# A change to a kernel

A Trainium2 kernel in raw Bass. Each change is traced through the code before it is run; then its result is given, and at the end why.

## The inputs

The reference program's inputs, by name, type and shape:

~~~text
x: float32 [4, 512, 256]
cond_1024: float32 [4, 256]
L0_cond_adaln_mamba_w: float32 [256, 768]
L0_cond_adaln_mamba_b: float32 [768]
L0_cond_adaln_mlp_w: float32 [256, 768]
L0_cond_adaln_mlp_b: float32 [768]
L0_cond_mlp_w1: float32 [256, 512]
L0_cond_mlp_w2: float32 [256, 512]
L0_cond_mlp_w3: float32 [512, 256]
L0_cond_fwd_in_w: float32 [256, 1024]
L0_cond_fwd_xproj_w: float32 [512, 640]
L0_cond_fwd_dt_bias: float32 [512]
L0_cond_fwd_A_log: float32 [512, 64]
L0_cond_fwd_D: float32 [512]
L0_cond_fwd_out_w: float32 [512, 256]
L0_cond_bwd_in_w: float32 [256, 1024]
L0_cond_bwd_xproj_w: float32 [512, 640]
L0_cond_bwd_dt_bias: float32 [512]
L0_cond_bwd_A_log: float32 [512, 64]
L0_cond_bwd_D: float32 [512]
L0_cond_bwd_out_w: float32 [512, 256]
L1_cond_mat_qkv_w: float32 [768, 256]
L1_cond_q_bias: float32 [256]
L1_cond_v_bias: float32 [256]
L1_cond_scale_mul: float32 [1, 16, 1, 1]
L1_cond_proj_w: float32 [256, 256]
L1_cond_proj_b: float32 [256]
L1_cond_ada_w: float32 [1536, 256]
L1_cond_ada_b: float32 [1536]
L1_cond_fc1_w: float32 [1024, 256]
L1_cond_fc1_b: float32 [1024]
L1_cond_fc2_w: float32 [256, 1024]
L1_cond_fc2_b: float32 [256]
~~~

## The kernel

This version passes the check below. Parts that the changes do not touch are left out, as marked.

~~~python
from contextlib import ExitStack
import concourse.bass as bass
from concourse import mybir
F32 = mybir.dt.float32
BF16 = mybir.dt.bfloat16
ALU = mybir.AluOpType
ACT = mybir.ActivationFunctionType
AX = mybir.AxisListType
P = 128
B = 4
L = 512
D = 256
DI = 512
NS = 64
HID = 512
FF = 1024
H = 16
HD = D // H
TT = L // P
KD = D // P
KI = DI // P
KH = HID // P
KF = FF // P
LANE = 32
HG = P // LANE
NG = H // HG
STEPS = TT * NG
UNITS = TT * H
LEAD = 31
LEAD_BANKS = 6
S_BANKS = 3
T_BANKS = HG
S_STEP = 3
PERIODS = UNITS // HG
S_PERIODS = (UNITS - LEAD) // S_STEP
Q_MAX_PERIOD = {HG * g - 2: g for g in range(1, NG)}
LANES_PERIOD = {HG * (g + 1) + 1: g for g in range(NG - 1)}
TURN_PERIODS = sorted(list(Q_MAX_PERIOD) + list(LANES_PERIOD)) + [PERIODS]
PAIR = 2
PAIRS = KI // PAIR
ROWS = 4
TURNS = NS // ROWS
HALF = ROWS // 2
SLOTS = 2
STATES = 3
DIAGS = 4
PRODUCT_AT = (3, 8, 13, 18, 24, 26, 28, 36, 41)
GROUP = 8
GROUPS = NS // GROUP
PITCH = P + 1
BATCH_ROWS = 2 * NS
TILE_CREDIT = SLOTS * KI
SUM_CREDIT = STATES * KI
WEIGH_CREDIT = HALF * PAIRS + 1
LN_BANK = 6
O_BANK = 4
O_LOW_BANK = 2
O_LOW_PERIOD = 12
Y_TURN_AT = (56, 57, 58, 59)
Y_COPY_AT = (57, 58, 59, 60)
PROJECT_AT = (60, 61, 62, 63)
V_BANK = 2
OUT_BANK = 4
FC1_BANKS = (4, 5, 0, 1, 2, 3, 6, 7)
FC1_TURN_AT = {0: 2, 2: 3}
KEEP = 2
MLP_BANKS = ((4, 5), (0, 1), (2, 3), (6, 7))
MLP_TURN_AT = {0: 2, 1: 3}
OUT_GATE_AT = (10, 22, 50, 58)
QK_BANK = 4
TURN_BANK = 6
LATE_TURN_AT = {1: 1, 4: 2, 7: 3}
INFLOW_BANKS = 2
GUEST_BANK = 2
SUM_LAG = 2 * KI + 2
DT_CAP = 30.0
IN_AT = (0, 1, 2, 4, 6, 8, 9, 10, 12, 13, 14, 15, 17, 18, 19, 20)
SKIP_AT = (3, 5, 7, 11)
TANH_AT = (4, 6, 10, 12, 15, 17, 20, 22)
TANH_REST_AT = (5, 7, 11, 13, 16, 18, 20, 23)
C_AT = (21, 22, 23, 24)
C_COPY_AT = 26
C_COPY_REST_AT = 27
DT_AT = ((26, 27, 28, 29), (32, 33, 34, 35), (36, 37, 38, 39), (40, 41, 42, 43))
DT_CAP_AT = (30, 36, 40, 44)
DT_CAP_REST_AT = (31, 37, 41, 45)
DT_EXP_AT = (32, 38, 42, 46)
DT_LOG_AT = (33, 39, 43, 47)
DT_READY_AT = (33, 39, 43, 47)
DT_READY_REST_AT = (34, 39, 43, 48)
DTX_AT = (34, 40, 44, 48)
B_TOK_AT = 30
B_COPY_AT = 31
DTX_TURN_AT = (49, 50, 52, 53)
DTX_COPY_AT = (51, 52, 54, 55)
AHEAD_STATS_AT = (2, 3, 8, 9)
AHEAD_AGGR_AT = 14
AHEAD_VAR_AT = 16
AHEAD_POWER_AT = 17
AHEAD_NORM_AT = (19, 23, 27, 31)
AHEAD_TURN_AT = (57, 58)
AHEAD_SHIFT_AT = (59, 60)
EPS_MAMBA = 1e-5
EPS_LN = 1e-6
EPS_NORM = 1e-12
MAX_SCALE_MUL = 4.605170185988092
SHIFT, SCALE = 0, 1
GATE_MAMBA, GATE_MLP, GAMMA1, GAMMA2 = range(4)
Q_BIAS, V_BIAS, PROJ_B, FC2_B = range(4)
INPUTS = {
# ... lines 111 to 132 left out
def build(nc, inp, out):
    ctx = ExitStack()
    with ctx:
        def sb(name, shape, dtype=F32):
            return ctx.enter_context(nc.sbuf_tensor(name, shape, dtype))
        def sem(name):
            return ctx.enter_context(nc.semaphore(name))
# ... lines 140 to 168 left out
        x_in = sb("x_in", [P, TT, D])
# ... lines 170 to 182 left out
        x_ssm, x_mlp = [part[:, 2 * i:2 * i + 2, :].rearrange("p r l -> p (r l)").rearrange("p (t d) -> p t d", d=D) for i in range(2)]
        x_att = x_ssm
        x_out = x_mlp
# ... lines 186 to 194 left out
        c_spill = nc.dram_tensor("c_spill", [2 * B, TURNS, 2, HALF * L], F32).ap()
        gate_spill = nc.dram_tensor("gate_spill", [B, 4 * D], F32).ap()
# ... lines 197 to 206 left out
        diag_ring = nc.dram_tensor("diag_ring", [2 * GROUP, P * PITCH], F32).ap()
# ... lines 208 to 228 left out
        o_t = state[:, 2:2 + KD, :]
# ... lines 230 to 232 left out
        banks = [ctx.enter_context(nc.psum_tensor(f"bank{i}", [P, 512], F32))[:] for i in range(8)]
# ... lines 234 to 274 left out
        ln_ready = sem("ln_ready")
# ... lines 276 to 352 left out
        neg_ready = sem("neg_ready")
        q_max_turned = sem("q_max_turned")
        q_max_ready = sem("q_max_ready")
        scores_t_mm = sem("scores_t_mm")
        probs_t_ready = sem("probs_t_ready")
        pv_mm = sem("pv_mm")
        lanes_ready = sem("lanes_ready")
        lanes_turned = sem("lanes_turned")
        sum_inv_ready = sem("sum_inv_ready")
        o_ready = sem("o_ready")
        o_turned = sem("o_turned")
        o_t_low = sem("o_t_low")
        o_t_high = sem("o_t_high")
        pads_zero = sem("pads_zero")
        fc1_mm = sem("fc1_mm")
        fc1_ready = sem("fc1_ready")
        SSM = ["dt_b", "a_log", "d_skip", "out_w"]
        REST = ["w3", "qkv_w", "row_b", "scale_mul", "proj_w", "fc1_b"]
        home = dict(cond=cond[:], mod_b=mod_b[:], gate_w=gate_w, dt_b=dt_b[:], a_log=a_log[:],
                    d_skip=d_skip[:], out_w=out_w[:], w3=w3[:], qkv_w=qkv_w[:], row_b=row_b[:], scale_mul=scale_mul[:],
                    proj_w=proj_w[:], fc1_b=fc1_b[:])
        ROW_INPUTS = ("row_b", "scale_mul")
        def load(eng, name, signal):
            src = inp[name].partition_broadcast(P) if name in ROW_INPUTS else inp[name]
            if name == "scale_mul":
                src = inp[name][0, :].partition_broadcast(P)
            eng.dma_start(home[name], src).then_inc(signal, 16)
        RES = 4
        x_of = [x_in, x_ssm, x_mlp, x_att, x_out]
        x_rows = inp["x"].rearrange("b (t p) d -> b p t d", p=P)
        out_rows = out.rearrange("b (t p) d -> b p t d", p=P)
        def lead_last(bank):
            return max(u for u in range(LEAD) if u % LEAD_BANKS == bank)
        def score_slot(u):
            n = u - LEAD
            return n + sum(p < n // S_STEP for p in TURN_PERIODS)
        def turn_slot(p):
            return min(p + 1, S_PERIODS) * S_STEP + TURN_PERIODS.index(p)
        def score_bank(u):
            return banks[u % LEAD_BANKS] if u < LEAD else banks[ring_bank(score_slot(u))]
        def ring_bank(slot):
            return (slot + 1) % S_BANKS
        def turn_bank(p):
            return banks[ring_bank(turn_slot(p))]
        def t_bank(v):
            return S_BANKS + (v + T_BANKS - 1) % T_BANKS
        def t_head(v):
            return (LEAD + v // HG * S_STEP + 2 + v % HG) % HG
        block = ctx.enter_context(nc.Block())
        @block.sync
        def _(sp):
# ... lines 404 to 406 left out
            def load_mod(i, signal):
                sp.dma_start(mod_w[:, :, i, :, :], inp["mod_w"][:, :, i, :, :]).then_inc(signal, 16)
            load(sp, "mod_b", mod_first_loaded)
            load_mod(0, mod_first_loaded)
            def load_in(d, kc):
                sp.dma_start(in_w[:, kc, :], inp["in_w"][d][:, kc, :]).then_inc(in_loaded, 16)
            def load_xproj(d, kc):
                sp.dma_start(xproj_w[:, kc, :], inp["xproj_w"][d][:, kc, :]).then_inc(xproj_loaded, 16)
            def load_fc1(kc):
                sp.dma_start(fc1_w[:, kc, :], inp["fc1_w"][:, kc, :]).then_inc(fc1_loaded, 16)
            def load_w12(w):
                sp.dma_start(w12[:, w, :, :], inp["w12"][:, w, :, :]).then_inc(w12_loaded, 16)
            def spill(n):
                sp.wait_ge(c_t_ready, n + 1)
                sp.dma_start(c_spill[n:n + 1].rearrange("a m h (j l) -> (a m h j) l", l=L), c_t).then_inc(c_spilled, 16)
            def load_gate_next(b):
                sp.dma_start(gate_next[:], gate_spill[b:b + 1, GATE_MAMBA * D:(GATE_MAMBA + 1) * D].rearrange("b d -> (b d)")
                             .partition_broadcast(P)).then_inc(gate_next_loaded, 16)
            def spread_rows(b, r):
                n, m, half = b * 2 + r // NS, r % NS // ROWS, r % ROWS // HALF
                sp.wait_ge(weighed, (b * BATCH_ROWS + r - HALF) * PAIRS + WEIGH_CREDIT)
                sp.dma_start(c_rows[:, half, :, :].rearrange("p j l -> p (j l)"),
                             c_spill[n:n + 1, m, half, :].partition_broadcast(P)).then_inc(c_loaded[half], 16)
            load_mod(1, mod_loaded)
            def scatter_diag(n, g):
                at = n * GROUPS + g
                sp.wait_ge(b_tok_ready, n + 1)
                if at > 1:
                    sp.wait_ge(diag_loaded[0], 16 * HALF * (at - 1))
                    sp.wait_ge(diag_loaded[1], 16 * HALF * (at - 1))
                slots = slice(at % 2 * GROUP, (at % 2 + 1) * GROUP)
                sp.dma_start(diag_cells[:, slots, 0], b_tok[:, n % 2, TT - 1, g * GROUP:(g + 1) * GROUP],
                             allow_slow_non_contiguous=True).then_inc(diag_scattered, 16)
            def load_diag(row):
                sp.wait_ge(diag_scattered, 16 * (row // GROUP + 1))
                if row >= DIAGS:
                    sp.wait_ge(inflow_turned, (row - HALF) * KI + TILE_CREDIT)
                slot, at = row % DIAGS, row % (2 * GROUP)
                sp.dma_start(b_diag[:, slot:slot + HALF, :], diag_squares[:, at:at + HALF, :]).then_inc(diag_loaded[slot // HALF], 16)
# ... lines 446 to 471 left out
            def batch(b, last):
                for r in range(0, BATCH_ROWS, HALF):
# ... lines 474 to 485 left out
                    if d == 0 and at == 2:
                        if b == 0:
                            sp.wait_ge(gate_spilled, 16)
                            load_gate_next(0)
                        sp.dma_start(x_in[:], x_rows[b]).then_inc(x_loaded, 16)
                    if d == 1 and at == 46:
                        sp.dma_start(gate[:].rearrange("p g d -> p (g d)"),
# ... lines 493 to 526 left out
                sp.wait_ge(out_ready, (b + 1) * TT)
                sp.dma_start(out_rows[b], x_out[:]).then_inc(out_stored, 16)
            for b in range(B):
                batch(b, b == B - 1)
# ... lines 531 to 544 left out
            def prepare(n, d, s):
                if s in DTX_AT:
                    k = DTX_AT.index(s)
                    pool.wait_ge(dt_ready, n * KI + k + 1)
                    pool.tensor_tensor(dtx[:, k, :], dt[:, d, k, :], xs[:, k, :], ALU.mult).then_inc(dtx_ready, 1)
            def look_ahead(b, s):
                if s == AHEAD_VAR_AT:
                    pool.wait_ge(ahead_aggr, (b + 1) * TT)
                    pool.tensor_scalar(var_eps[:], mean_var[:, :, 1], EPS_MAMBA, None, ALU.add).then_inc(ahead_var, 1)
                if s == AHEAD_POWER_AT:
                    pool.wait_ge(ahead_var, b + 1)
                    pool.tensor_tensor(rstd[:], var_eps[:], minus_half[:].to_broadcast([P, TT]), ALU.pow).then_inc(ahead_power, 1)
                if s in AHEAD_NORM_AT:
                    t = AHEAD_NORM_AT.index(s)
                    pool.wait_ge(ahead_power, b + 1)
                    pool.tensor_scalar(x_norm[:, t, :], x_ahead[:, t, :], mean_var[:, t, 0:1], rstd[:, t:t + 1],
                                       ALU.subtract, ALU.mult).then_inc(ahead_norm, 1)
            def gate_out(i):
                pool.wait_ge(gate_next_loaded, 16)
                part_w = out_w[:, i // 2, i % 2 * PAIR:(i % 2 + 1) * PAIR, :]
                pool.tensor_tensor(part_w, part_w, gate_next[:].unsqueeze(1).to_broadcast([P, PAIR, D]),
                                   ALU.mult).then_inc(out_w_gated, 1)
            def gate_next_out(b):
                pool.wait_ge(gate_next_loaded, (b + 1) * 16)
                pool.wait_ge(out_w_loaded, b * 16)
                all_w = out_w[:].rearrange("p a k d -> p (a k) d")
                pool.tensor_tensor(all_w, all_w, gate_next[:].unsqueeze(1).to_broadcast([P, 2 * KI, D]),
                                   ALU.mult).then_inc(out_w_gated, 1)
            def weigh(b, r):
                pool.wait_ge(c_loaded[r % ROWS // HALF], (b * 2 * TURNS + r // ROWS + 1) * 16)
                c_row = c_rows[:, r % ROWS // HALF, r % HALF, :].unsqueeze(1)
                state_row = state_slots[r % STATES]
                if r < BATCH_ROWS - 2:
                    pool.wait_ge(scanned, (b * BATCH_ROWS + r + 1) * KI + TILE_CREDIT)
                    pool.tensor_tensor(state_row, state_row, c_row.to_broadcast([P, KI, L]), ALU.mult).then_inc(weighed, PAIRS)
                    return
                for h in range(PAIRS if r < BATCH_ROWS - 1 else PAIRS - 1):
                    pair = state_row[:, h * PAIR:(h + 1) * PAIR, :]
                    pool.wait_ge(scanned, (b * BATCH_ROWS + r) * KI + (h + 1) * PAIR + TILE_CREDIT)
                    pool.tensor_tensor(pair, pair, c_row.to_broadcast([P, PAIR, L]), ALU.mult).then_inc(weighed, 1)
# ... lines 585 to 640 left out
        def _(act):
# ... lines 642 to 645 left out
            def ln(b, i):
                n = (b * 3 + i - 1) * TT
                if b == 0 and i == 1:
                    act.wait_ge(mod_ready, 4)
                def shift(t):
                    act.wait_ge(ln_turned, n + t + 1)
                    for f in range(KD):
                        act.activation(h_t[:, f, t * P:(t + 1) * P], banks[LN_BANK + t % 2][:, f * P:(f + 1) * P], ACT.Identity,
                                       bias=mod[:, i, SHIFT, f, b:b + 1], scale=mod[:, i, SCALE, f, b:b + 1]).then_inc(ln_ready, 1)
                def root(t):
                    act.wait_ge(ln_aggr, n + t + 1)
                    act.activation(std[:, t:t + 1], mean_var[:, t, 1:2], ACT.Sqrt, bias=eps_of).then_inc(ln_std, 1)
                def copy_rows(t):
                    if i == 3:
                        act.activation(x_att[:, t, :], banks[t][:, 0:D], ACT.Copy).then_inc(res_copied, 1)
                eps_of = eps[:, 0:1] if i == 1 else eps[:, 1:2]
                if i == 2:
                    for t in range(TT):
                        root(t)
                        if t:
                            shift(t - 1)
                    shift(TT - 1)
                    return
                root(0)
                root(1)
                shift(0)
                shift(1)
                root(2)
                copy_rows(0)
                root(3)
                copy_rows(1)
                for t in (2, 3):
                    shift(t)
                    copy_rows(t)
            def prepare(n, d, s):
# ... lines 681 to 698 left out
                if s == B_COPY_AT:
                    act.wait_ge(b_tok_mm, n + 1)
                    act.activation(b_tok[:, d, :, :], guest[0].rearrange("p (t c) -> p t c", c=P)[:, :, 0:NS],
                                   ACT.Copy).then_inc(b_tok_ready, 1)
                if s in DTX_COPY_AT:
                    k = DTX_COPY_AT.index(s)
                    act.wait_ge(dtx_turned, n * KI + k + 1)
                    act.activation(dtx_tok[:, d, :, k * P:(k + 1) * P], guest[k % 2].rearrange("p (t c) -> p t c", c=P),
                                   ACT.Copy).then_inc(dtx_tok_ready, 1)
            def look_ahead(b, s):
                if s == AHEAD_SHIFT_AT[1]:
                    act.wait_ge(ahead_turned, (b + 1) * KD)
                    act.wait_ge(mod_half, 1)
                    act.activation(h_ssm[:, 1, :], guest[0], ACT.Identity, bias=mod[:, 0, SHIFT, 1, b:b + 1],
                                   scale=mod[:, 0, SCALE, 1, b:b + 1]).then_inc(h_high_ready, 1)
            def feed_scan(b, r):
# ... lines 715 to 722 left out
                for t in range(TT - 1):
                    last_tok = act.activation(inflow_tok[:, r % SLOTS, t, :], dtx_tok[:, d, t, :], ACT.Copy,
                                              scale=b_tok[:, d, t, s:s + 1])
                if s in PRODUCT_AT:
                    last_tok = act.activation(last_block[:, r % SLOTS, :], dtx_tok[:, d, TT - 1, :], ACT.Copy,
                                              scale=b_tok[:, d, TT - 1, s:s + 1])
                last_tok.then_inc(inflow_tok_ready, 1)
# ... lines 730 to 745 left out
            def batch(b, last):
                for r in range(BATCH_ROWS):
# ... lines 748 to 756 left out
                    if d == 1 and s in Y_COPY_AT:
                        k = Y_COPY_AT.index(s)
                        act.wait_ge(y_low_turned, b * KI + k + 1)
                        act.activation(y_chan[0][:, k, :], guest[k % 2], ACT.Copy).then_inc(y_low_ready, 1)
                act.preload_act_table_set("sqrt_and_others")
                for t in range(TT):
                    act.wait_ge(y_turned, b * TT + t + 1)
                    act.activation(y_chan[1][:, :, t * P:(t + 1) * P], banks[KI + t].rearrange("p (k c) -> p k c", c=P),
                                   ACT.Copy).then_inc(y_high_ready, 1)
                ln(b, 1)
                for m in range(KH):
# ... lines 768 to 770 left out
                def root(t):
                    act.wait_ge(norm_sq_ready, b * TT + t + 1)
                    act.activation(norm[:, t, :], norm_sq[:, t, :], ACT.Sqrt).then_inc(norm_ready, 1)
                for t in range(TT):
                    act.wait_ge(q_ready, b * TT + t + 1)
                    act.activation(qk[:, t, D:2 * D], banks[QK_BANK + t % 2][:, D:2 * D], ACT.Copy)
                    act.activation(qk_sq[:, t, D:2 * D], banks[QK_BANK + t % 2][:, D:2 * D], ACT.Square).then_inc(k_ready, 1)
                    act.activation(qk_sq[:, t, 0:D], qk[:, t, 0:D], ACT.Square).then_inc(sq_ready, 1)
# ... lines 779 to 782 left out
                for i in range(2):
                    act.wait_ge(v_mm, b * TT + 2 * i + 2)
                    act.activation(v_ones[:, 2 * i:2 * i + 2, :, 0:HD],
                                   banks[V_BANK + i].rearrange("p (t h e) -> p t h e", t=2, e=HD), ACT.Copy).then_inc(v_ready, 1)
                for i in range(1, 2 * NG):
                    g = i // 2
                    act.wait_ge(qk_turned, b * 2 * NG + i + 1)
                    to = k_t[:, g, :] if i % 2 else q_t[:, g, :]
                    act.activation(to, banks[TURN_BANK + i % 2], ACT.Copy).then_inc(qk_t_ready, 1)
                def lanes(g):
                    act.wait_ge(pv_mm, (b * NG + g + 1) * TT)
                    act.activation(o_lanes[:, g, :], banks[7], ACT.Copy).then_inc(lanes_ready, 1)
                act.wait_ge(q_max_turned, b * NG + 1)
                act.activation(q_t[:, 0, :], banks[7], ACT.Copy).then_inc(q_max_ready, 1)
                for v in range(UNITS):
                    g, at = v // STEPS, v % STEPS
                    act.wait_ge(scores_t_mm, b * UNITS + v + 1)
                    if v >= len(probs_t):
                        act.wait_ge(pv_mm, b * NG * TT + (v - len(probs_t)) // HG + 1)
                    act.activation(probs_t[v % len(probs_t)], banks[t_bank(v)], ACT.Exp,
                                   scale=-1.0).then_inc(probs_t_ready, 1)
                    if g and at == HG - 1:
                        lanes(g - 1)
                lanes(NG - 1)
                act.preload_act_table_set("sqrt_and_others")
                act.wait_ge(o_turned, (b + 1) * 2)
                act.activation(o_t[:, 1, 0:L // 2], banks[O_BANK + 1][:, 0:L // 2], ACT.Copy).then_inc(o_t_high, 1)
                ln(b, 3)
                for m in range(KF):
                    act.wait_ge(fc1_mm, b * KF + m + 1)
                    act.activation(gelu_h[:, m, :], banks[FC1_BANKS[m]], ACT.Gelu, bias=fc1_b[:, m:m + 1]).then_inc(fc1_ready, 1)
                if not last:
                    act.preload_act_table_set("exp_and_others")
                    feed_scan(b + 1, 0)
                    feed_scan(b + 1, 1)
            for b in range(B):
                batch(b, b == B - 1)
        @block.tensor
        def _(pe):
# ... lines 822 to 826 left out
            def modulate(i):
                c = cond if i < 2 else silu_cond
                for w in range(2):
                    for f in range(KD):
                        at = (w * KD + f) * B
                        for kc in range(KD):
                            last = pe.matmul(banks[KI + i][:, at:at + B], mod_w[:, kc, i, w, f * P:(f + 1) * P], c[:, kc, :],
                                             start=(kc == 0), stop=(kc == KD - 1))
                last.then_inc(mod_mm, 1)
            def gates(h):
                c = silu_cond if h else cond
                for kc in range(KD):
                    last = pe.matmul(banks[KI + h][0:B, :], c[:, kc, :],
                                     gate_w[:, kc, 2 * h:2 * h + 2, :].rearrange("p g d -> p (g d)"),
                                     start=(kc == 0), stop=(kc == KD - 1))
                last.then_inc(gate_mm, 1)
            def ln_turn(b, i, t):
                n = (b * 3 + i - 1) * TT + t
                pe.wait_ge(ln_norm, n + 1)
                if t > 1:
                    pe.wait_ge(ln_ready, (n - 1) * KD)
                for f in range(KD):
                    last = pe.transpose(banks[LN_BANK + t % 2][:, f * P:(f + 1) * P], x_norm[:, t, f * P:(f + 1) * P], ident[:])
                last.then_inc(ln_turned, 1)
            def ln_wait(b, i, t):
                pe.wait_ge(ln_ready, ((b * 3 + i - 1) * TT + t + 1) * KD)
            def ln(b, i):
                for t in range(TT):
                    ln_turn(b, i, t)
                    for _ in range(KEEP):
                        pe.matmul(banks[O_BANK][:, 0:D], ident[:], qkv_w[:, 0, 0:D], start=True, stop=True)
                ln_wait(b, i, TT - 1)
            def halves(to, lhs, rhs, h, start, stop):
                out = None
                for half in h:
                    c = slice(half * L // 2, (half + 1) * L // 2)
                    out = pe.matmul(to[:, c], lhs, rhs[:, c], start=start and half == 0, stop=stop, skip_group_check=True)
                return out
            def prepare(n, d, s, h=(0, 1), first=False):
# ... lines 866 to 929 left out
            def look_ahead(b, s, n):
                if s in AHEAD_TURN_AT:
                    f = AHEAD_TURN_AT.index(s)
                    if f == 0:
                        pe.wait_ge(ahead_norm, (b + 1) * TT)
                        if n is not None:
                            pe.wait_ge(dtx_tok_ready, (n + 1) * KI)
                    for t in range(TT):
                        last = pe.transpose(guest[1 - f][:, t * P:(t + 1) * P], x_norm[:, t, f * P:(f + 1) * P], ident[:])
                    last.then_inc(ahead_turned, 1)
            def turn_inflow(b, r, k):
# ... lines 941 to 945 left out
                pe.wait_ge(scanned, row * KI + k - INFLOW_BANKS + 1 + TILE_CREDIT)
                to = banks[k % INFLOW_BANKS]
                if r % NS in PRODUCT_AT:
                    for t in range(TT):
                        tile = inflow_tok[:, r % SLOTS, t, :] if t < TT - 1 else last_block[:, r % SLOTS, :]
                        last = pe.transpose(to[:, t * P:(t + 1) * P], tile[:, k * P:(k + 1) * P], ident[:])
                    last.then_inc(inflow_turned, 1)
                    return
                for t in range(TT - 1):
                    pe.transpose(to[:, t * P:(t + 1) * P], inflow_tok[:, r % SLOTS, t, k * P:(k + 1) * P], ident[:])
                pe.matmul(to[:, (TT - 1) * P:TT * P], dtx_tok[:, d, TT - 1, k * P:(k + 1) * P],
                          b_diag[:, r % DIAGS, :], start=True, stop=True).then_inc(inflow_turned, 1)
            def sum_up(b, r, k):
# ... lines 959 to 974 left out
                last.then_inc(summed, 1)
            def skip_term(d, k, half):
                for t in (2 * half, 2 * half + 1):
                    last = pe.matmul(banks[KI + t][:, k * P:(k + 1) * P], xs[:, k, t * P:(t + 1) * P], d_diag[:, d, k, :],
                                     start=False, stop=True, skip_group_check=True)
                if half:
                    last.then_inc(skip_summed, 1)
            def scan_row(b, r, last):
# ... lines 983 to 1004 left out
            def turn_low(b, k):
                if k < 2:
                    pe.wait_ge(dtx_tok_ready, (b * 2 + (2 if b == B - 1 else 3)) * KI)
                else:
                    pe.wait_ge(y_low_ready, b * KI + k - 1)
                for t in range(TT):
                    last = pe.transpose(guest[k % 2][:, t * P:(t + 1) * P], y_tok[:, 0, t, k * P:(k + 1) * P], ident[:])
                last.then_inc(y_low_turned, 1)
            def project_low(b, t, k):
                if t == PAIR and k == 0:
                    pe.wait_ge(out_w_gated, len(OUT_GATE_AT) + b)
                pe.wait_ge(y_low_ready, b * KI + max(k, t) + 1)
                pe.matmul(banks[t][:, 0:D], y_chan[0][:, k, t * P:(t + 1) * P], out_w[:, 0, k, :], start=(k == 0), stop=False)
            def project(d, t, tiles=range(KI)):
                for k in tiles:
                    last = pe.matmul(banks[t][:, 0:D], y_chan[d][:, k, t * P:(t + 1) * P], out_w[:, d, k, :],
                                     start=(d == 0 and k == 0), stop=(d == 1 and k == KI - 1))
                if d == 1:
                    last.then_inc(res_mm, 1)
            def turn_high(b, t):
                pe.wait_ge(y_ready, (b * 2 + 1) * TT + t + 1)
                for k in range(KI):
                    last = pe.transpose(banks[KI + t][:, k * P:(k + 1) * P], y_tok[:, 1, t, k * P:(k + 1) * P], ident[:])
                last.then_inc(y_turned, 1)
            def add_rows(t):
                pe.matmul(banks[t][:, 0:D], ident[:], x_mlp[:, t, :], start=True, stop=False)
            def project_heads(t, f):
                last = pe.matmul(banks[t][:, 0:D], o_t[:, f, t * P:(t + 1) * P], proj_g[:, f, :], start=False, stop=(f == KD - 1))
                if f == KD - 1:
                    last.then_inc(res_mm, 1)
            def turn_o(f, to):
                for t in range(TT):
                    last = pe.transpose(to[:, t * P:(t + 1) * P], o_rows[:, t, f * P:(f + 1) * P], ident[:])
                last.then_inc(o_turned, 1)
            pe.wait_ge(mod_first_loaded, 32)
            modulate(0)
            pe.wait_ge(mod_loaded, 32)
            modulate(1)
            for at in range(NS):
                look_ahead(0, at, None)
            modulate(2)
            for at in range(NS):
                prepare(0, 0, at, first=True)
            pe.wait_ge(mod_last_loaded, 16)
# ... lines 1049 to 1053 left out
            def batch(b, last):
# ... lines 1055 to 1066 left out
                    sum_up(b, r, k)
                project(0, 0, range(PAIR, KI))
                for t in range(TT):
                    turn_high(b, t)
                    project(0, 1, (t,))
                for t in range(TT):
                    pe.wait_ge(y_high_ready, b * TT + t + 1)
                    project(1, t)
                    if t > 1:
                        ln_turn(b, 1, t - 2)
                def mlp_half(m, w, half):
                    for kc in range(KD):
                        out = halves(banks[MLP_BANKS[m][w]], w12[:, w, kc, m * P:(m + 1) * P], h_t[:, kc, :], (half,),
                                     kc == 0, kc == KD - 1)
                    return out
                pe.wait_ge(rest_loaded, 16 * len(REST))
                pe.wait_ge(w12_loaded, 32 * (b + 1))
                ln_wait(b, 1, 1)
                for m in range(KH):
                    if max(MLP_BANKS[m]) < TT:
                        pe.wait_ge(res_ready, b * 2 * TT + max(MLP_BANKS[m]) + 1)
                    if min(MLP_BANKS[m]) >= LN_BANK:
                        ln_wait(b, 1, TT - 1)
                    for w in range(2):
                        mlp_half(m, w, 0)
                    if m in MLP_TURN_AT:
                        ln_turn(b, 1, MLP_TURN_AT[m])
                for m in range(KH):
                    for w in range(2):
                        mlp_half(m, w, 1).then_inc(mlp_mm, 1)
# ... lines 1097 to 1108 left out
                for t in range(TT):
                    ln_wait(b, 2, t)
                    pe.wait_ge(res_ready, (b * 2 + 1) * TT + t + 1)
                    if t > 1:
# ... lines 1113 to 1120 left out
                def value_tile(t):
                    to = banks[V_BANK + t // 2][:, t % 2 * D:(t % 2 + 1) * D]
                    pe.matmul(to, ident[0:1, 0:1].to_broadcast([1, P]), row_b[0:1, V_BIAS, :], start=True, stop=False,
                              skip_group_check=True)
                    for kc in range(KD):
                        last = pe.matmul(to, h_t[:, kc, t * P:(t + 1) * P], qkv_w[:, kc, 2 * D:3 * D], start=False,
                                         stop=(kc == KD - 1), skip_group_check=True)
                    last.then_inc(v_mm, 1)
                for t in range(TT):
                    value_tile(t)
                def turn_heads(g):
                    for i in range(2):
                        if g:
                            pe.wait_ge(qk_t_ready, b * (2 * NG - 1) + 2 * (g - 1) + i)
                        for t in range(TT):
                            pe.wait_ge(qk_unit, b * TT + t + 1)
                            last = pe.transpose(banks[TURN_BANK + i][:, t * P:(t + 1) * P], qk_pad[:, t, i * NG + g, :], ident[:])
                        last.then_inc(qk_turned, 1)
# ... lines 1139 to 1155 left out
                def scores(u):
# ... lines 1157 to 1166 left out
                    pe.matmul(score_bank(u), q_t[a, g, t * P:(t + 1) * P], k_t[a, g, :], start=True,
                              stop=True).then_inc(scores_mm, 1)
                def turn_q_max(g, to):
                    pe.wait_ge(neg_ready, b * UNITS + (g + 1) * STEPS)
                    for t in range(TT):
                        last = pe.transpose(to[:, t * P:(t + 1) * P], qk_pad[:, t, g, :], ident[:])
                    last.then_inc(q_max_turned, 1)
                def scores_t(v):
# ... lines 1175 to 1186 left out
                def weigh(j):
                    g, kt = j // TT, j % TT
                    pe.wait_ge(probs_t_ready, b * UNITS + (j + 1) * HG)
                    if g and kt == 0:
                        pe.wait_ge(lanes_ready, b * NG + g)
                    for v in range(j * HG, (j + 1) * HG):
                        i = t_head(v)
                        last = pe.matmul(banks[7][i * LANE:(i + 1) * LANE, :], v_ones[:, kt, g * HG + i, :],
                                         probs_t[v % len(probs_t)], start=(kt == 0),
                                         stop=(kt == TT - 1), tile_position=(0, i * LANE))
                    last.then_inc(pv_mm, 1)
                def turn_lanes(g, to):
                    pe.wait_ge(lanes_ready, b * NG + g + 1)
                    for t in range(TT):
                        last = pe.transpose(to[:, t * P:(t + 1) * P], o_lanes[:, g, t * P:(t + 1) * P], ident[:])
                    last.then_inc(lanes_turned, 1)
                for u in range(LEAD):
# ... lines 1204 to 1209 left out
                for j in range(PERIODS):
# ... lines 1211 to 1224 left out
                        scores(u + 2)
                    if j:
                        weigh(j - 1)
                    if j in TURN_PERIODS:
                        slot_free(turn_slot(j))
                        if j in Q_MAX_PERIOD:
                            turn_q_max(Q_MAX_PERIOD[j], turn_bank(j))
                        else:
                            turn_lanes(LANES_PERIOD[j], turn_bank(j))
                    if j == O_LOW_PERIOD:
                        pe.wait_ge(q_max_ready, (b + 1) * NG)
                        pe.wait_ge(o_ready, b * NG + 2)
                        turn_o(0, banks[O_LOW_BANK])
                    if j == PERIODS - 2:
                        pe.wait_ge(mlp_biased, b + 1)
                        pe.wait_ge(o_ready, b * NG + 2)
                        pe.wait_ge(o_t_low, b + 1)
                        add_rows(1)
                        add_rows(2)
                    if j == PERIODS - 1:
                        pe.wait_ge(o_ready, b * NG + 3)
                        add_rows(0)
                        pe.wait_ge(probs_t_ready, b * UNITS + UNITS - 2)
                        add_rows(3)
                weigh(PERIODS - 1)
                pe.wait_ge(proj_gated, b + 1)
                for t in range(TT):
                    project_heads(t, 0)
                turn_lanes(NG - 1, banks[7])
                pe.wait_ge(o_ready, (b + 1) * NG)
                turn_o(1, banks[O_BANK + 1])
                pe.wait_ge(o_t_high, b * 2 + 1)
                project_heads(0, 1)
                project_heads(1, 1)
                pe.wait_ge(o_t_high, (b + 1) * 2)
                project_heads(2, 1)
                project_heads(3, 1)
                def fc1_half(m, half):
                    for kc in range(KD):
                        last = halves(banks[FC1_BANKS[m]], fc1_w[:, kc, m * P:(m + 1) * P], h_t[:, kc, :], (half,),
                                      kc == 0, kc == KD - 1)
                    return last
                for t in range(2):
                    ln_turn(b, 3, t)
                    for _ in range(KEEP):
                        pe.matmul(banks[O_BANK][:, 0:D], ident[:], qkv_w[:, 0, 0:D], start=True, stop=True)
                pe.wait_ge(fc1_loaded, 16 * KD * (b + 1))
                ln_wait(b, 3, 1)
                for m in range(KF):
                    if FC1_BANKS[m] < TT:
                        pe.wait_ge(res_copied, b * TT + FC1_BANKS[m] + 1)
                    if FC1_BANKS[m] >= LN_BANK:
                        ln_wait(b, 3, TT - 1)
                    fc1_half(m, 0)
                    if m in FC1_TURN_AT:
                        ln_turn(b, 3, FC1_TURN_AT[m])
                for m in range(KF):
                    fc1_half(m, 1).then_inc(fc1_mm, 1)
                pe.wait_ge(fc2_gated, b + 1)
                for t in range(TT):
# ... lines 1285 to 1293 left out
        def _(dve):
# ... lines 1295 to 1310 left out
            def gates(h):
                if h == 0:
                    dve.wait_ge(gates_loaded, 32)
                dve.wait_ge(gate_mm, h + 1)
                dve.tensor_tensor(gate_all[:, 2 * h:2 * h + 2, :].rearrange("b g d -> b (g d)"), banks[KI + h][0:B, :],
                                  gate_b[:, 2 * h:2 * h + 2, :].rearrange("b g d -> b (g d)"), ALU.add).then_inc(gate_ready, 1)
            def spread(b, i, t):
                n = (b * 3 + i) * TT + t
                dve.wait_ge(ln_stat, n + 1)
                dve.bn_aggr(mean_var[:, t, :], stats[:, t, :]).then_inc(ln_aggr, 1)
            def normalise(b, i, t, x):
                n = (b * 3 + i) * TT + t
                dve.wait_ge(ln_std, n + 1)
                dve.reciprocal(rstd[:, t:t + 1], std[:, t:t + 1]).then_inc(ln_rstd, 1)
                dve.wait_ge(ln_rstd, n + 1)
                dve.scalar_tensor_tensor(x_norm[:, t, :], x, mean_var[:, t, 0:1], rstd[:, t:t + 1].to_broadcast([P, D]),
                                         ALU.subtract, ALU.mult).then_inc(ln_norm, 1)
            def residual_ln(b, i):
                x, to = x_of[i], x_of[i + 1]
                for t in range(TT):
                    n = (b * 2 + i) * TT + t
                    dve.wait_ge(res_mm, (b * RES + i) * TT + t + 1)
                    dve.tensor_tensor(to[:, t, :], banks[t][:, 0:D], x[:, t, :], ALU.add).then_inc(res_ready, 1)
                    if t:
                        spread(b, i, t - 1)
                    dve.wait_ge(res_ready, n + 1)
                    dve.bn_stats(stats[:, t, :], to[:, t, :]).then_inc(ln_stat, 1)
                    if t:
                        normalise(b, i, t - 1, to[:, t - 1, :])
                spread(b, i, TT - 1)
                normalise(b, i, TT - 1, to[:, TT - 1, :])
            def summed_ln(b, i):
                for t in range(TT):
                    dve.wait_ge(res_mm, (b * RES + i) * TT + t + 1)
                    dve.bn_stats(stats[:, t, :], banks[t][:, 0:D]).then_inc(ln_stat, 1)
                    if t:
                        normalise(b, i, t - 1, banks[t - 1][:, 0:D])
                    spread(b, i, t)
                normalise(b, i, TT - 1, banks[TT - 1][:, 0:D])
            def part_of(s, at, rest):
                if at == rest:
                    return slice(0, L)
                return slice(0, L // 2) if s == at else slice(L // 2, L)
            def prepare(n, d, s):
                for m in range(2 * KI):
# ... lines 1356 to 1358 left out
                    if s == TANH_AT[m]:
                        dve.wait_ge(tanh_ready, n * 2 * KI + m + 1)
                    to = xs[:, m, c] if m < KI else silu_z[:, d, m - KI, c]
                    last = dve.scalar_tensor_tensor(to, part[:, m % KI, c], 1.0, guest[m % 2][:, c], ALU.add, ALU.mult)
                    if s == TANH_REST_AT[m]:
# ... lines 1364 to 1388 left out
            def look_ahead(b, s):
# ... lines 1390 to 1398 left out
                if s == AHEAD_SHIFT_AT[0]:
                    dve.wait_ge(ahead_turned, b * KD + 1)
                    dve.wait_ge(mod_half, 1)
                    dve.tensor_scalar(h_ssm[:, 0, :], guest[1], mod[:, 0, SCALE, 0, b:b + 1],
                                      mod[:, 0, SHIFT, 0, b:b + 1], ALU.mult, ALU.add).then_inc(h_low_ready, 1)
            def scan_row(b, r, tiles):
                row = b * BATCH_ROWS + r
                time = slice(None, None, -1) if r // NS else slice(None)
                for k in tiles:
                    dve.wait_ge(decay_ready, row * KI + k + 1)
                    dve.wait_ge(inflow_turned, row * KI + k + 1 + TILE_CREDIT)
                    dve.wait_ge(summed, (row - STATES) * KI + k + 1 + SUM_CREDIT)
                    slot = r % SLOTS * KI + k
                    dve.tensor_tensor_scan(state_slots[r % STATES][:, k, time], decay[:, slot, time],
                                           banks[k % INFLOW_BANKS][:, time], 0.0, ALU.mult, ALU.add).then_inc(scanned, 1)
            def gate_rows(b, d):
                dve.wait_ge(summed, (b * 2 + d + 1) * NS * KI + SUM_CREDIT)
                for t in range(TT):
                    dve.tensor_tensor(y_tok[:, d, t, :], banks[KI + t], silu_z[:, d, t, :], ALU.mult).then_inc(y_ready, 1)
# ... lines 1418 to 1436 left out
            def batch(b, last):
# ... lines 1438 to 1466 left out
                def sum_squares(t):
                    dve.wait_ge(sq_ready, b * TT + t + 1)
                    dve.tensor_reduce(norm_sq[:, t, :], qk_sq[:, t, :].rearrange("p (h e) -> p h e", e=HD), AX.X,
                                      ALU.add).then_inc(norm_sq_ready, 1)
                def unit(t):
                    dve.wait_ge(norm_ready, b * TT + t + 1)
                    dve.tensor_scalar(norm_max[:, t, :], norm[:, t, :], EPS_NORM, None, ALU.max).then_inc(norm_max_ready, 1)
                    dve.wait_ge(norm_max_ready, b * TT + t + 1)
                    dve.reciprocal(norm_inv[:, t, :], norm_max[:, t, :]).then_inc(norm_inv_ready, 1)
                    dve.wait_ge(norm_inv_ready, b * TT + t + 1)
                    dve.tensor_tensor(norm_inv[:, t, :], norm_inv[:, t, :], qk_scale[:], ALU.mult).then_inc(qk_inv_ready, 1)
                    dve.wait_ge(qk_inv_ready, b * TT + t + 1)
                    pad = qk_pad[:, t, :, :].rearrange("p g (h e) -> p (g h) e", e=LANE)
                    dve.tensor_tensor(pad[:, :, 0:HD], qk[:, t, :].rearrange("p (h e) -> p h e", e=HD),
                                      norm_inv[:, t, :].unsqueeze(2).to_broadcast([P, 2 * H, HD]),
                                      ALU.mult).then_inc(qk_unit, 1)
# ... lines 1483 to 1499 left out
                def least(u):
                    t, g, i = u % STEPS // HG, u // STEPS, u % HG
                    dve.wait_ge(scores_mm, b * UNITS + u + 1)
                    lane = i * LANE + HD
                    dve.tensor_reduce(qk_pad[:, t, g, lane:lane + 1], score_bank(u), AX.X,
                                      ALU.min).then_inc(neg_ready, 1)
                def divide(g, at):
                    o = at.rearrange("p (t i e) -> p t i e", t=TT, e=LANE)
                    dve.wait_ge(lanes_turned, b * NG + g + 1)
                    dve.reciprocal(sum_inv[:, g % 2, :, :], o[:, :, :, HD]).then_inc(sum_inv_ready, 1)
                    dve.wait_ge(sum_inv_ready, b * NG + g + 1)
                    dve.tensor_tensor(o_rows[:, :, g * HG * HD:(g + 1) * HG * HD].rearrange("p t (i e) -> p t i e", e=HD),
                                      o[:, :, :, 0:HD], sum_inv[:, g % 2, :, :].unsqueeze(3).to_broadcast([P, TT, HG, HD]),
                                      ALU.mult).then_inc(o_ready, 1)
                for u in range(LEAD):
                    least(u)
                for j in range(PERIODS):
                    if j < S_PERIODS:
                        for m in range(S_STEP):
                            least(LEAD + j * S_STEP + m)
                    if j in Q_MAX_PERIOD:
                        g = Q_MAX_PERIOD[j]
                        dve.wait_ge(q_max_turned, b * NG + g + 1)
                        dve.tensor_copy(q_t[:, g, :], turn_bank(j)).then_inc(q_max_ready, 1)
                    if j in LANES_PERIOD:
                        divide(LANES_PERIOD[j], turn_bank(j))
                    if j == O_LOW_PERIOD:
                        dve.wait_ge(o_turned, b * 2 + 1)
                        dve.tensor_copy(o_t[:, 0, :], banks[O_LOW_BANK]).then_inc(o_t_low, 1)
                divide(NG - 1, banks[7])
                dve.wait_ge(o_turned, (b + 1) * 2)
                dve.wait_ge(o_t_high, b * 2 + 1)
                dve.tensor_copy(o_t[:, 1, L // 2:L], banks[O_BANK + 1][:, L // 2:L]).then_inc(o_t_high, 1)
                summed_ln(b, 2)
                dve.wait_ge(att_biased, b + 1)
                for t in range(TT):
                    dve.wait_ge(res_mm, (b * RES + 3) * TT + t + 1)
                    dve.tensor_tensor(x_out[:, t, :], banks[OUT_BANK + t][:, 0:D], x_att[:, t, :], ALU.add).then_inc(out_ready, 1)
            for b in range(B):
                batch(b, b == B - 1)
def kernel(**inputs):
    import numpy as np
    import concourse.bacc as bacc
    from concourse.bass_utils import run_bass_kernel_spmd
    a = {k: np.asarray(v) for k, v in inputs.items()}
    def cut(w):
        return w.reshape(-1, P, *w.shape[1:]).swapaxes(0, 1)
    mamba_w, mlp_w, ada_w = a["L0_cond_adaln_mamba_w"], a["L0_cond_adaln_mlp_w"], a["L1_cond_ada_w"].T
    mamba_b, mlp_b, ada_b = a["L0_cond_adaln_mamba_b"], a["L0_cond_adaln_mlp_b"], a["L1_cond_ada_b"]
    def col(w, i):
        return w[..., i * D:(i + 1) * D]
# ... lines 1551 to 1556 left out
    def both(name):
        return np.stack([cut(a[f"L0_cond_{d}_{name}"]) for d in ("fwd", "bwd")], 1)
# ... lines 1559 to 1583 left out
    for name, shape in INPUTS.items():
        arrays[f"in_{name}"] = np.ascontiguousarray(laid[name]).reshape(shape)
        aps[name] = nc.dram_tensor(f"in_{name}", shape, F32, kind="ExternalInput").ap()
    out = nc.dram_tensor("out", [B, L, D], F32, kind="ExternalOutput").ap()
# ... lines 1588 to 1591 left out
~~~

## The check

Each version is built for the chip and then run in the instruction-level simulator with its race detector on. The run must end, and the outputs must be finite and agree with the reference within bounds. A version can fail by a data race, a semaphore race, a deadlock, NaN or inf, wrong values, a read of memory that it has not written, or a refusal by the build. The simulator fills memory that was never written with NaN and refuses most reads of bytes that still belong to an earlier tile.

## Change 1, to the kernel above

~~~diff
--- before.py
+++ after.py
@@ -362,7 +362,8 @@
         o_ready = sem("o_ready")
         o_turned = sem("o_turned")
         o_t_low = sem("o_t_low")
-        o_t_high = sem("o_t_high")
+        o_t_first = sem("o_t_first")
+        o_t_last = sem("o_t_last")
         pads_zero = sem("pads_zero")
         fc1_mm = sem("fc1_mm")
         fc1_ready = sem("fc1_ready")
@@ -378,7 +379,7 @@
                 src = inp[name][0, :].partition_broadcast(P)
             eng.dma_start(home[name], src).then_inc(signal, 16)
         RES = 4
-        x_of = [x_in, x_ssm, x_mlp, x_att, x_out]
+        x_of = [x_in, x_ssm, x_mlp]
         x_rows = inp["x"].rearrange("b (t p) d -> b p t d", p=P)
         out_rows = out.rearrange("b (t p) d -> b p t d", p=P)
         def lead_last(bank):
@@ -805,8 +806,8 @@
                         lanes(g - 1)
                 lanes(NG - 1)
                 act.preload_act_table_set("sqrt_and_others")
-                act.wait_ge(o_turned, (b + 1) * 2)
-                act.activation(o_t[:, 1, 0:L // 2], banks[O_BANK + 1][:, 0:L // 2], ACT.Copy).then_inc(o_t_high, 1)
+                act.wait_ge(o_turned, b * 3 + 2)
+                act.activation(o_t[:, 1, 0:L // 2], banks[O_BANK][:, 0:L // 2], ACT.Copy).then_inc(o_t_first, 1)
                 ln(b, 3)
                 for m in range(KF):
                     act.wait_ge(fc1_mm, b * KF + m + 1)
@@ -848,6 +849,8 @@
                 for f in range(KD):
                     last = pe.transpose(banks[LN_BANK + t % 2][:, f * P:(f + 1) * P], x_norm[:, t, f * P:(f + 1) * P], ident[:])
                 last.then_inc(ln_turned, 1)
+            def ln_wait_first(b, i, t):
+                pe.wait_ge(ln_ready, ((b * 3 + i - 1) * TT + t) * KD + 1)
             def ln_wait(b, i, t):
                 pe.wait_ge(ln_ready, ((b * 3 + i - 1) * TT + t + 1) * KD)
             def ln(b, i):
@@ -1032,8 +1035,8 @@
                 last = pe.matmul(banks[t][:, 0:D], o_t[:, f, t * P:(t + 1) * P], proj_g[:, f, :], start=False, stop=(f == KD - 1))
                 if f == KD - 1:
                     last.then_inc(res_mm, 1)
-            def turn_o(f, to):
-                for t in range(TT):
+            def turn_o(f, to, tiles):
+                for t in tiles:
                     last = pe.transpose(to[:, t * P:(t + 1) * P], o_rows[:, t, f * P:(f + 1) * P], ident[:])
                 last.then_inc(o_turned, 1)
             pe.wait_ge(mod_first_loaded, 32)
@@ -1076,12 +1079,14 @@
                         ln_turn(b, 1, t - 2)
                 def mlp_half(m, w, half):
                     for kc in range(KD):
+                        if kc and (m, w, half) == (0, 0, 0):
+                            ln_wait(b, 1, 1)
                         out = halves(banks[MLP_BANKS[m][w]], w12[:, w, kc, m * P:(m + 1) * P], h_t[:, kc, :], (half,),
                                      kc == 0, kc == KD - 1)
                     return out
                 pe.wait_ge(rest_loaded, 16 * len(REST))
                 pe.wait_ge(w12_loaded, 32 * (b + 1))
-                ln_wait(b, 1, 1)
+                ln_wait_first(b, 1, 1)
                 for m in range(KH):
                     if max(MLP_BANKS[m]) < TT:
                         pe.wait_ge(res_ready, b * 2 * TT + max(MLP_BANKS[m]) + 1)
@@ -1234,7 +1239,7 @@
                     if j == O_LOW_PERIOD:
                         pe.wait_ge(q_max_ready, (b + 1) * NG)
                         pe.wait_ge(o_ready, b * NG + 2)
-                        turn_o(0, banks[O_LOW_BANK])
+                        turn_o(0, banks[O_LOW_BANK], range(TT))
                     if j == PERIODS - 2:
                         pe.wait_ge(mlp_biased, b + 1)
                         pe.wait_ge(o_ready, b * NG + 2)
@@ -1252,15 +1257,18 @@
                     project_heads(t, 0)
                 turn_lanes(NG - 1, banks[7])
                 pe.wait_ge(o_ready, (b + 1) * NG)
-                turn_o(1, banks[O_BANK + 1])
-                pe.wait_ge(o_t_high, b * 2 + 1)
+                turn_o(1, banks[O_BANK], (0, 1))
+                turn_o(1, banks[O_BANK + 1], (2, 3))
+                pe.wait_ge(o_t_first, b + 1)
                 project_heads(0, 1)
                 project_heads(1, 1)
-                pe.wait_ge(o_t_high, (b + 1) * 2)
+                pe.wait_ge(o_t_last, b + 1)
                 project_heads(2, 1)
                 project_heads(3, 1)
                 def fc1_half(m, half):
                     for kc in range(KD):
+                        if kc and (m, half) == (0, 0):
+                            ln_wait(b, 3, 1)
                         last = halves(banks[FC1_BANKS[m]], fc1_w[:, kc, m * P:(m + 1) * P], h_t[:, kc, :], (half,),
                                       kc == 0, kc == KD - 1)
                     return last
@@ -1269,7 +1277,7 @@
                     for _ in range(KEEP):
                         pe.matmul(banks[O_BANK][:, 0:D], ident[:], qkv_w[:, 0, 0:D], start=True, stop=True)
                 pe.wait_ge(fc1_loaded, 16 * KD * (b + 1))
-                ln_wait(b, 3, 1)
+                ln_wait_first(b, 3, 1)
                 for m in range(KF):
                     if FC1_BANKS[m] < TT:
                         pe.wait_ge(res_copied, b * TT + FC1_BANKS[m] + 1)
@@ -1524,12 +1532,11 @@
                     if j in LANES_PERIOD:
                         divide(LANES_PERIOD[j], turn_bank(j))
                     if j == O_LOW_PERIOD:
-                        dve.wait_ge(o_turned, b * 2 + 1)
+                        dve.wait_ge(o_turned, b * 3 + 1)
                         dve.tensor_copy(o_t[:, 0, :], banks[O_LOW_BANK]).then_inc(o_t_low, 1)
                 divide(NG - 1, banks[7])
-                dve.wait_ge(o_turned, (b + 1) * 2)
-                dve.wait_ge(o_t_high, b * 2 + 1)
-                dve.tensor_copy(o_t[:, 1, L // 2:L], banks[O_BANK + 1][:, L // 2:L]).then_inc(o_t_high, 1)
+                dve.wait_ge(o_turned, (b + 1) * 3)
+                dve.tensor_copy(o_t[:, 1, L // 2:L], banks[O_BANK + 1][:, L // 2:L]).then_inc(o_t_last, 1)
                 summed_ln(b, 2)
                 dve.wait_ge(att_biased, b + 1)
                 for t in range(TT):
~~~

### Trace

**Step 1. Hunks.**
1. `o_t_high` becomes `o_t_first` and `o_t_last`.
2. `x_of` shrinks to `[x_in, x_ssm, x_mlp]`.
3. ScalarE copy into `o_t[:, 1, 0:256]`: waits `o_turned >= 3b+2`, reads bank 4 instead of 5, increments `o_t_first`.
4. New `ln_wait_first` on `ln_ready`.
5. `turn_o` takes `tiles`.
6. `mlp_half(0,0,0)`: full `ln_wait(b,1,1)` moves before `kc=1`; `ln_wait_first` stands before the loop.
7. `turn_o(0, banks[2], range(TT))`.
8. `turn_o(1, ...)` splits: tiles 0,1 to bank 4, tiles 2,3 to bank 5; waits on `o_t_first`, `o_t_last`; `fc1_half(0,0)` gets the inner `ln_wait(b,3,1)`.
9. `ln_wait_first(b,3,1)` before fc1.
10. VectorE waits `o_turned >= 3b+1` and `3(b+1)`; its wait on `o_t_high` goes; it increments `o_t_last`.

**Step 2. `x_of`.** The printed reader is `x, to = x_of[i], x_of[i + 1]` in `residual_ln`. `res_ready` counts `(b * 2 + i) * TT + t`, so i is 0 or 1 and the largest index is 2. The third norm goes through `summed_ln(b, 2)`, which does not index the list. The calls to `residual_ln` lie in the left-out part of `batch`.

**Step 3. `o_turned` counts.** Three `turn_o` calls per batch, one increment each, all from TensorE.
- b=0: 1 (bank 2), 2 (bank 4), 3 (bank 5). Waits: VectorE 1, ScalarE 2, VectorE 3.
- b=1: 4, 5, 6. Waits: 4, 5, 6.
- b=3: 10, 11, 12. Waits: 10, 11, 12.

Only the last transpose of each call increments. The Trainium skill, "TensorE: Matmul & The Clock Gate", states that matmuls finish in program order and that a transpose is a matmul, so one increment covers the call. `o_t_first` has one producer (ScalarE) and `o_t_last` one (VectorE), once per batch each, waited for at `b + 1`. Each value can be met by one increment only.

**Step 4. Columns.** `to[:, t*128:(t+1)*128]` puts t=0,1 in bank 4 columns 0:256, which ScalarE reads as `banks[O_BANK][:, 0:L // 2]`. It puts t=2,3 in bank 5 columns 256:512, which VectorE reads as `[:, L // 2:L]`. `project_heads(0,1)` and `(1,1)` read `o_t[:, 1, 0:256]` behind `o_t_first`; `(2,1)` and `(3,1)` read 256:512 behind `o_t_last`. Every byte read is written first, and a ScalarE fp32 read of PSUM into SBUF is legal.

**Step 5. Is bank 4 free when `turn_o(1, banks[4], (0, 1))` writes it?** This is the new PSUM write. `t_bank(v) = 3 + (v + 3) % 4` gives v=60→6, 61→3, 62→4, 63→5. So bank 4's last reader in the ring is the Exp of v=62, whose increment brings `probs_t_ready` to 64b+63. `weigh(PERIODS - 1)` has j=15 and waits `probs_t_ready >= b*64 + 64` before its matmuls, and it precedes `turn_o` on TensorE. ScalarE is the only producer, so all 64 Exps are done. The lead scores also use bank 4 (u=4,...,28, read by `least`); `turn_q_max(3)` waits `neg_ready >= 64b+64` at j=10. `add_rows` and `project_heads` hold banks 0 to 3, so no open accumulation shares bank 4 and the transposes clear nobody's bits. The bank is free.

**Step 6. The removed wait `o_t_high >= 2b+1` on VectorE.** It kept ScalarE and VectorE off bank 5 together. The Trainium skill, "PSUM — Partial Sum Buffer", warns that two engines on one bank and quadrant collide even on disjoint columns, and read against read. Now ScalarE reads bank 4 while TensorE writes bank 5, and VectorE reads bank 5 only after `o_turned` reaches 3(b+1). The SBUF targets `o_t[:, 1, 0:256]` and `[256:512]` are disjoint. Nothing else in VectorE's stream leaned on that wait: `summed_ln` waits `res_mm`, which `project_heads(0,1)` raises behind `o_t_first`.

**Step 7. Later writers of banks 4 and 5.** The `KEEP` matmuls write `banks[O_BANK][:, 0:D]`, now the very bytes ScalarE copies. They follow `pe.wait_ge(o_t_first, b + 1)` on TensorE, and that increment is attached to the copy. `fc1_half(0, 0)` on bank 4 comes later still. `fc1_half(1, 0)` writes `FC1_BANKS[1] = 5`, behind `pe.wait_ge(o_t_last, b + 1)`. Both reads are finished before the overwrite.

**Step 8. `ln_wait_first` arithmetic.** `shift(t)` issues f=0 then f=1, each incrementing `ln_ready`, and ScalarE is the only producer. With n = (3b+i−1)·4 the increments above 2n are: +1 (t0,f0), +2 (t0,f1), +3 (t1,f0), +4 (t1,f1). `ln_wait_first(b,i,1)` waits (n+1)·2+1 = 2n+3; `ln_wait(b,i,1)` waits 2n+4.
- b=0, i=1: 3 and 4.
- b=0, i=3: n=8, 19 and 20.
- b=1, i=1: n=12, 27 and 28.
- b=3, i=3: n=44, 91 and 92.

For i=1 and i=3 ScalarE's order is `shift(0)`, `shift(1)`, and later `shift(2)`, `shift(3)`, matching that list. The matmul at kc=0, half 0, reads `h_t[:, 0, 0:256]`, which is (t0,f0) and (t1,f0), increments +1 and +3. A count of 2n+3 means the first three have all fired, since +4 and beyond are issued after them on an in-order queue.

**Step 9. The matmul at kc=0 beside the fourth activation.** That activation writes `h_t[:, 1, 128:256]` and reads bank 7 (`LN_BANK + 1`). The matmul reads `h_t[:, 0, 0:256]` and writes bank 4 (`MLP_BANKS[0][0]`, `FC1_BANKS[0]`). No bytes and no bank are shared. kc=1 reads `h_t[:, 1, 0:256]` behind the inner `ln_wait`, whose condition `kc and (m, w, half) == (0, 0, 0)` is true exactly there; every later matmul follows it on TensorE. The wait falls inside an accumulation group on bank 4, between `start` and `stop`, and no other instruction touches that bank in between.

**Step 10. Did the old wait at 2n+4 also free bank 4?** Before the MLP, bank 4 holds `turn_high(b, 0)`, read by ScalarE's `y_chan[1]` copy; TensorE has already passed `y_high_ready >= 4b+4`. Before fc1, step 7 covers it. `ln_turn(b, i, 2)` and `(b, i, 3)` keep their own waits `(n - 1) * KD`, at 2n+2 and 2n+4, guarding banks 6 and 7.

**Step 11. Cycles.** 2n+3 and 2n+4 need only `ln_turn` for t=0,1, issued before these waits. ScalarE's wait 3b+2 needs `o_ready >= 4b+4` from `divide(NG - 1, ...)`, which stands before VectorE's wait 3(b+1). Both `turn_o` calls are issued with no wait between them, so every count is reachable.

**Step 12. Forecast.** Each suspicion closed on a printed line. The riskiest new access is the transpose pair into bank 4, closed by `pe.wait_ge(probs_t_ready, b * UNITS + (j + 1) * HG)` in `weigh(15)`, with the reuse by the `KEEP` matmuls closed by `pe.wait_ge(o_t_first, b + 1)`. `scores_t`, `slot_free` and parts of `batch` are left out and carry the remaining doubt. The version should pass.

Verdict before the run: it passes the check (chance of passing: 92 in 100).

### Result

The version passed the check. It also gave the right result on a Trainium2 chip.

## Why change 1 passed

A near version failed with a data race:

~~~text
PsumBankConflict: PSUM bank conflict (core 0): Activation READ(bank5) and the earlier DVE READ(bank5) both use PSUM bank 5, partitions 0-31, and nothing orders them: the earlier instruction is DVE instruction #792 and engine Activation is only synchronized with DVE instructions through #791.
Prior Instruction I-38993 : DVE TensorCopy wait:S[o_turned]>=2 out=[dt.float32@states_set+1792:[[4096, 128], [1, 256]]] in=[dt.float32@bank5_set+256:[[512, 128], [1, 256]]]  update:S[o_t_last]++1
[cut]
~~~

From that version to this one:

~~~diff
--- before.py
+++ after.py
@@ -807,6 +807,6 @@
                 lanes(NG - 1)
                 act.preload_act_table_set("sqrt_and_others")
-                act.wait_ge(o_turned, (b + 1) * 2)
-                act.activation(o_t[:, 1, 0:L // 2], banks[O_BANK + 1][:, 0:L // 2], ACT.Copy).then_inc(o_t_first, 1)
+                act.wait_ge(o_turned, b * 3 + 2)
+                act.activation(o_t[:, 1, 0:L // 2], banks[O_BANK][:, 0:L // 2], ACT.Copy).then_inc(o_t_first, 1)
                 ln(b, 3)
                 for m in range(KF):
@@ -1036,6 +1036,6 @@
                 if f == KD - 1:
                     last.then_inc(res_mm, 1)
-            def turn_o(f, to):
-                for t in range(TT):
+            def turn_o(f, to, tiles):
+                for t in tiles:
                     last = pe.transpose(to[:, t * P:(t + 1) * P], o_rows[:, t, f * P:(f + 1) * P], ident[:])
                 last.then_inc(o_turned, 1)
@@ -1240,5 +1240,5 @@
                         pe.wait_ge(q_max_ready, (b + 1) * NG)
                         pe.wait_ge(o_ready, b * NG + 2)
-                        turn_o(0, banks[O_LOW_BANK])
+                        turn_o(0, banks[O_LOW_BANK], range(TT))
                     if j == PERIODS - 2:
                         pe.wait_ge(mlp_biased, b + 1)
@@ -1258,5 +1258,6 @@
                 turn_lanes(NG - 1, banks[7])
                 pe.wait_ge(o_ready, (b + 1) * NG)
-                turn_o(1, banks[O_BANK + 1])
+                turn_o(1, banks[O_BANK], (0, 1))
+                turn_o(1, banks[O_BANK + 1], (2, 3))
                 pe.wait_ge(o_t_first, b + 1)
                 project_heads(0, 1)
@@ -1532,8 +1533,8 @@
                         divide(LANES_PERIOD[j], turn_bank(j))
                     if j == O_LOW_PERIOD:
-                        dve.wait_ge(o_turned, b * 2 + 1)
+                        dve.wait_ge(o_turned, b * 3 + 1)
                         dve.tensor_copy(o_t[:, 0, :], banks[O_LOW_BANK]).then_inc(o_t_low, 1)
                 divide(NG - 1, banks[7])
-                dve.wait_ge(o_turned, (b + 1) * 2)
+                dve.wait_ge(o_turned, (b + 1) * 3)
                 dve.tensor_copy(o_t[:, 1, L // 2:L], banks[O_BANK + 1][:, L // 2:L]).then_inc(o_t_last, 1)
                 summed_ln(b, 2)
~~~

The weak place is the removal of VectorE's `dve.wait_ge(o_t_high, b * 2 + 1)`. In the original kernel both copies into `o_t[:, 1, ...]` read `banks[O_BANK + 1]`, and that wait held VectorE's copy until ScalarE's had finished.

The deciding rule is in the Trainium skill, "PSUM — Partial Sum Buffer": two engines may not use one bank and quadrant at once, even read against read on disjoint columns. The message applies the same rule.

The near version dropped the wait but left both copies on bank 5, each behind `o_turned >= (b + 1) * 2` only. The message names the VectorE side: I-38993, waiting `o_turned>=2`, reading `bank5_set+256`, raising `o_t_last`. The Activation side is cut from the message, but the code leaves only the copy that raises `o_t_first`: ScalarE's Exps on bank 5 finish before `o_turned` reaches 2, and its later reads stand behind the `ln_aggr` wait in `ln(b, 3)`, which VectorE raises after its own copy.

This version separates the banks. `turn_o(1, banks[O_BANK], (0, 1))` puts tiles 0 and 1 in bank 4, which ScalarE reads at `b * 3 + 2`. `turn_o(1, banks[O_BANK + 1], (2, 3))` puts tiles 2 and 3 in bank 5, which VectorE reads at `(b + 1) * 3`.

Bank 4 is free for the new transposes because `weigh(PERIODS - 1)` has waited for all 64 Exps of the batch. The `KEEP` matmuls overwrite it only behind `pe.wait_ge(o_t_first, b + 1)`.

The trace in hindsight. Step 6 decided it: it named the removed wait, the read-against-read bank rule, and the split over banks 4 and 5. That is exactly the fault of the near version. Step 12 ranked the new write to bank 4 as riskiest instead. Step 5 assumed that no left-out line uses bank 4 after the Exp of v=62, and Step 2 rested on left-out calls to `residual_ln`, so Step 12's claim that each suspicion closed on a printed line is too strong. The pass settles both doubts for the simulator's run, and the chip run gave the right result.

To carry over. When a change removes a wait between a ScalarE and a VectorE read of PSUM, check the bank each one reads afterwards: disjoint columns of one bank and quadrant still collide, so they need different banks, different quadrants or an ordering. Then trace the last reader and next writer of any bank newly brought in, and recount the semaphore whose increments per batch changed.
